# Moving the step-scaled SSD input `xd` from the Vector engine to the Scalar engine, with new ordering around bank `cx`

A Trainium2 kernel in raw Bass, reviewed for correctness before it was run.

## The reference

~~~python
import numpy as np
import jax
import jax.numpy as jnp
def _softmax(x, axis=-1):
    return jax.nn.softmax(x, axis=axis)
def _gelu(x):
    return jax.nn.gelu(x, approximate=True)
def _silu(x):
    return jax.nn.silu(x)
def _sigmoid(x):
    return jax.nn.sigmoid(x)
def _layernorm(x, axis=-1, eps=1e-05):
    m = jnp.mean(x, axis=axis, keepdims=True)
    v = jnp.var(x, axis=axis, keepdims=True)
    return (x - m) / jnp.sqrt(v + eps)
def _scatter_add(tgt, idx, src, axis=0):
    return tgt.at[idx].add(src)
def _segment_sum(src, seg, n):
    return jax.ops.segment_sum(src, seg, n)
kernel_name = 'mk_lm_tower_d1_tok_ids768_r4_43e9fb'
def setup_inputs(seed: int=0):
    np.random.seed(seed)
    _w = jnp.asarray
    def _rec_inputs():
        import jax
        import jax.numpy as jnp
        _rk = jax.random.key(seed)
        x = jax.random.randint(jax.random.fold_in(_rk, 1), (64, 128), 0, 12564, jnp.int32)
        return x
    x = _rec_inputs()
    def _L0_tok_setup():
        import jax, jax.numpy as jnp
        import numpy as np
        VOCAB = 50257
        DIM = 192
        BATCH = 8
        SEQ = 1024
        QMAX = 127.0
        EPS = 1e-08
        key = jax.random.key(seed)
        k_ids, k_w = jax.random.split(key)
        input_ids = jax.random.randint(k_ids, (BATCH, SEQ), 0, VOCAB, dtype=jnp.int64)
        weight = jax.random.normal(k_w, (VOCAB, DIM), dtype=jnp.float32) * 0.02
        return {'input': input_ids, 'weight': weight}
    _L0_tok_all = _L0_tok_setup()
    _L0_tok_in = {k: v for k, v in _L0_tok_all.items() if k in ('weight',)}
    del _L0_tok_all
    def _L0_attn_setup():
        import jax, jax.numpy as jnp
        import numpy as np
        B_SZ, SEQ = (2, 1024)
        D_MODEL, D_STATE, D_CONV, HEADDIM = (192, 128, 4, 64)
        D_INNER = 384
        NHEADS = D_INNER // HEADDIM
        D_XBC = D_INNER + 2 * D_STATE
        D_PROJ = 2 * D_INNER + 2 * D_STATE + NHEADS
        CHUNK = 128
        EPS = 1e-05
        def segsum(x):
            T = x.shape[-1]
            xc = jnp.cumsum(x, axis=-1)
            d = xc[..., :, None] - xc[..., None, :]
            mask = jnp.tril(jnp.ones((T, T), bool))
            return jnp.where(mask, d, -jnp.inf)
        def ssd(xd, Adt, B, C):
            b, L, H, P = xd.shape
            c, Q = (L // CHUNK, CHUNK)
            xd = xd.reshape(b, c, Q, H, P)
            Adt = Adt.reshape(b, c, Q, H).transpose(0, 3, 1, 2)
            Bc = B.reshape(b, c, Q, -1)
            Cc = C.reshape(b, c, Q, -1)
            A_cum = jnp.cumsum(Adt, axis=-1)
            Lmat = jnp.exp(segsum(Adt))
            CB = jnp.einsum('bcln,bcsn->bcls', Cc, Bc)
            Y_diag = jnp.einsum('bcls,bhcls,bcshp->bclhp', CB, Lmat, xd)
            decay_states = jnp.exp(A_cum[..., -1:] - A_cum)
            states = jnp.einsum('bcln,bhcl,bclhp->bchpn', Bc, decay_states, xd)
            A_last = A_cum[..., -1]
            decay_chunk = jnp.exp(segsum(jnp.pad(A_last, ((0, 0), (0, 0), (1, 0)))))
            states_pad = jnp.concatenate([jnp.zeros_like(states[:, :1]), states], axis=1)
            prev = jnp.einsum('bhzc,bchpn->bzhpn', decay_chunk, states_pad)[:, :-1]
            Y_off = jnp.einsum('bcln,bhcl,bchpn->bclhp', Cc, jnp.exp(A_cum), prev)
            return (Y_diag + Y_off).reshape(b, L, H, P)
        key = jax.random.key(seed)
        ks = jax.random.split(key, 10)
        feature = jax.random.normal(ks[0], (B_SZ, SEQ, D_MODEL), jnp.float32)
        in_proj_w = jax.random.normal(ks[1], (D_PROJ, D_MODEL), jnp.float32) * 0.02
        conv_w = jax.random.normal(ks[2], (D_XBC, D_CONV), jnp.float32) * 0.2
        conv_b = jax.random.normal(ks[3], (D_XBC,), jnp.float32) * 0.02
        dt_bias = jnp.log(jnp.expm1(jax.random.uniform(ks[4], (NHEADS,), jnp.float32, 0.001, 0.1)))
        A_log = jnp.log(jax.random.uniform(ks[5], (NHEADS,), jnp.float32, 1.0, 16.0))
        D = jax.random.normal(ks[6], (NHEADS,), jnp.float32) * 0.1 + 1.0
        norm_w = jnp.ones((D_INNER,), jnp.float32)
        out_proj_w = jax.random.normal(ks[7], (D_MODEL, D_INNER), jnp.float32) * 0.02
        gate1 = jnp.float32(0.6)
        return {'feature': feature, 'gate1': gate1, 'in_proj_w': in_proj_w, 'conv_w': conv_w, 'conv_b': conv_b, 'dt_bias': dt_bias, 'A_log': A_log, 'D': D, 'norm_w': norm_w, 'out_proj_w': out_proj_w}
    _L0_attn_all = _L0_attn_setup()
    _L0_attn_in = {k: v for k, v in _L0_attn_all.items() if k in ('gate1', 'in_proj_w', 'conv_w', 'conv_b', 'dt_bias', 'A_log', 'D', 'norm_w', 'out_proj_w')}
    del _L0_attn_all
    def _L0_ffn_setup():
        import jax, jax.numpy as jnp
        import numpy as np
        B, S, H, F = (4, 256, 192, 768)
        EC, EU = (4, 4)
        CAP_FACTOR = 1.0
        def _ffn(x, W1, b1, W2, b2):
            return jax.nn.gelu(x @ W1 + b1, approximate=False) @ W2 + b2
        def _expert_mix(h, route, W1, b1, W2, b2, n_exp):
            out = jnp.zeros_like(h)
            for e in range(n_exp):
                m = (route == e).astype(h.dtype)[:, None]
                out = out + m * _ffn(h, W1[e], b1[e], W2[e], b2[e])
            return out
        def _drop_mask(route, pmax, capacity):
            N = route.shape[0]
            order = jnp.lexsort((-jax.lax.stop_gradient(pmax), route))
            rs = route[order]
            starts = jnp.searchsorted(rs, rs, side='left')
            rank_sorted = jnp.arange(N) - starts
            rank = jnp.zeros((N,), jnp.int32).at[order].set(rank_sorted.astype(jnp.int32))
            return rank >= capacity
        key = jax.random.key(seed)
        ks = jax.random.split(key, 8)
        def w(k, shape, s=0.02):
            return jax.random.normal(k, shape, jnp.float32) * s
        return {'hidden_states': jax.random.normal(ks[0], (B, S, H), jnp.float32), 'Wsc': w(ks[1], (H, EC)), 'bsc': jnp.zeros((EC,), jnp.float32), 'W1c': w(ks[2], (EC, H, F)), 'b1c': jnp.zeros((EC, F), jnp.float32), 'W2c': w(ks[3], (EC, F, H)), 'b2c': jnp.zeros((EC, H), jnp.float32), 'Wsu': w(ks[4], (H, EU)), 'bsu': jnp.zeros((EU,), jnp.float32), 'W1u': w(ks[5], (EU, H, F)), 'b1u': jnp.zeros((EU, F), jnp.float32), 'W2u': w(ks[6], (EU, F, H)), 'b2u': jnp.zeros((EU, H), jnp.float32)}
    _L0_ffn_all = _L0_ffn_setup()
    _L0_ffn_in = {k: v for k, v in _L0_ffn_all.items() if k in ('Wsc', 'bsc', 'W1c', 'b1c', 'W2c', 'b2c', 'Wsu', 'bsu', 'W1u', 'b1u', 'W2u', 'b2u')}
    del _L0_ffn_all
    return {'x': x, 'L0_tok_weight': _L0_tok_in['weight'], 'L0_attn_gate1': _L0_attn_in['gate1'], 'L0_attn_in_proj_w': _L0_attn_in['in_proj_w'], 'L0_attn_conv_w': _L0_attn_in['conv_w'], 'L0_attn_conv_b': _L0_attn_in['conv_b'], 'L0_attn_dt_bias': _L0_attn_in['dt_bias'], 'L0_attn_A_log': _L0_attn_in['A_log'], 'L0_attn_D': _L0_attn_in['D'], 'L0_attn_norm_w': _L0_attn_in['norm_w'], 'L0_attn_out_proj_w': _L0_attn_in['out_proj_w'], 'L0_ffn_Wsc': _L0_ffn_in['Wsc'], 'L0_ffn_bsc': _L0_ffn_in['bsc'], 'L0_ffn_W1c': _L0_ffn_in['W1c'], 'L0_ffn_b1c': _L0_ffn_in['b1c'], 'L0_ffn_W2c': _L0_ffn_in['W2c'], 'L0_ffn_b2c': _L0_ffn_in['b2c'], 'L0_ffn_Wsu': _L0_ffn_in['Wsu'], 'L0_ffn_bsu': _L0_ffn_in['bsu'], 'L0_ffn_W1u': _L0_ffn_in['W1u'], 'L0_ffn_b1u': _L0_ffn_in['b1u'], 'L0_ffn_W2u': _L0_ffn_in['W2u'], 'L0_ffn_b2u': _L0_ffn_in['b2u']}
def reference(x, L0_tok_weight, L0_attn_gate1, L0_attn_in_proj_w, L0_attn_conv_w, L0_attn_conv_b, L0_attn_dt_bias, L0_attn_A_log, L0_attn_D, L0_attn_norm_w, L0_attn_out_proj_w, L0_ffn_Wsc, L0_ffn_bsc, L0_ffn_W1c, L0_ffn_b1c, L0_ffn_W2c, L0_ffn_b2c, L0_ffn_Wsu, L0_ffn_bsu, L0_ffn_W1u, L0_ffn_b1u, L0_ffn_W2u, L0_ffn_b2u):
    import jax
    import jax.numpy as jnp
    def _L0_tok_ref(input, weight):
        import jax, jax.numpy as jnp
        import numpy as np
        VOCAB = 50257
        DIM = 192
        BATCH = 8
        SEQ = 1024
        QMAX = 127.0
        EPS = 1e-08
        scale = jnp.max(jnp.abs(weight), axis=-1, keepdims=True) / QMAX
        scale = jnp.maximum(scale, EPS)
        qw = jnp.clip(jnp.round(weight / scale), -QMAX, QMAX) * scale
        return qw[input]
    def _L0_attn_ref(feature, gate1, in_proj_w, conv_w, conv_b, dt_bias, A_log, D, norm_w, out_proj_w):
        import jax, jax.numpy as jnp
        import numpy as np
        B_SZ, SEQ = (2, 1024)
        D_MODEL, D_STATE, D_CONV, HEADDIM = (192, 128, 4, 64)
        D_INNER = 384
        NHEADS = D_INNER // HEADDIM
        D_XBC = D_INNER + 2 * D_STATE
        D_PROJ = 2 * D_INNER + 2 * D_STATE + NHEADS
        CHUNK = 128
        EPS = 1e-05
        def segsum(x):
            T = x.shape[-1]
            xc = jnp.cumsum(x, axis=-1)
            d = xc[..., :, None] - xc[..., None, :]
            mask = jnp.tril(jnp.ones((T, T), bool))
            return jnp.where(mask, d, -jnp.inf)
        def ssd(xd, Adt, B, C):
            b, L, H, P = xd.shape
            c, Q = (L // CHUNK, CHUNK)
            xd = xd.reshape(b, c, Q, H, P)
            Adt = Adt.reshape(b, c, Q, H).transpose(0, 3, 1, 2)
            Bc = B.reshape(b, c, Q, -1)
            Cc = C.reshape(b, c, Q, -1)
            A_cum = jnp.cumsum(Adt, axis=-1)
            Lmat = jnp.exp(segsum(Adt))
            CB = jnp.einsum('bcln,bcsn->bcls', Cc, Bc)
            Y_diag = jnp.einsum('bcls,bhcls,bcshp->bclhp', CB, Lmat, xd)
            decay_states = jnp.exp(A_cum[..., -1:] - A_cum)
            states = jnp.einsum('bcln,bhcl,bclhp->bchpn', Bc, decay_states, xd)
            A_last = A_cum[..., -1]
            decay_chunk = jnp.exp(segsum(jnp.pad(A_last, ((0, 0), (0, 0), (1, 0)))))
            states_pad = jnp.concatenate([jnp.zeros_like(states[:, :1]), states], axis=1)
            prev = jnp.einsum('bhzc,bchpn->bzhpn', decay_chunk, states_pad)[:, :-1]
            Y_off = jnp.einsum('bcln,bhcl,bchpn->bclhp', Cc, jnp.exp(A_cum), prev)
            return (Y_diag + Y_off).reshape(b, L, H, P)
        b, L, _ = feature.shape
        zxbcdt = feature @ in_proj_w.T
        z = zxbcdt[..., :D_INNER]
        xBC = zxbcdt[..., D_INNER:D_INNER + D_XBC]
        dt = jax.nn.softplus(zxbcdt[..., -NHEADS:] + dt_bias)
        xp = jnp.pad(xBC, ((0, 0), (D_CONV - 1, 0), (0, 0)))
        xconv = sum((conv_w[:, k] * xp[:, k:k + L, :] for k in range(D_CONV))) + conv_b
        xBC = jax.nn.silu(xconv)
        x = xBC[..., :D_INNER].reshape(b, L, NHEADS, HEADDIM)
        Bm = xBC[..., D_INNER:D_INNER + D_STATE]
        Cm = xBC[..., D_INNER + D_STATE:]
        A = -jnp.exp(A_log)
        y = ssd(x * dt[..., None], dt * A, Bm, Cm) + D[:, None] * x
        y = y.reshape(b, L, D_INNER)
        y = y * jax.nn.silu(z)
        y = y * jax.lax.rsqrt(jnp.mean(y * y, axis=-1, keepdims=True) + EPS) * norm_w
        out = y @ out_proj_w.T
        return jax.nn.sigmoid(gate1) * out + feature
    def _L0_ffn_ref(hidden_states, Wsc, bsc, W1c, b1c, W2c, b2c, Wsu, bsu, W1u, b1u, W2u, b2u):
        import jax, jax.numpy as jnp
        import numpy as np
        B, S, H, F = (4, 256, 192, 768)
        EC, EU = (4, 4)
        CAP_FACTOR = 1.0
        def _ffn(x, W1, b1, W2, b2):
            return jax.nn.gelu(x @ W1 + b1, approximate=False) @ W2 + b2
        def _expert_mix(h, route, W1, b1, W2, b2, n_exp):
            out = jnp.zeros_like(h)
            for e in range(n_exp):
                m = (route == e).astype(h.dtype)[:, None]
                out = out + m * _ffn(h, W1[e], b1[e], W2[e], b2[e])
            return out
        def _drop_mask(route, pmax, capacity):
            N = route.shape[0]
            order = jnp.lexsort((-jax.lax.stop_gradient(pmax), route))
            rs = route[order]
            starts = jnp.searchsorted(rs, rs, side='left')
            rank_sorted = jnp.arange(N) - starts
            rank = jnp.zeros((N,), jnp.int32).at[order].set(rank_sorted.astype(jnp.int32))
            return rank >= capacity
        shp = hidden_states.shape
        h = hidden_states.reshape(-1, shp[-1])
        N = h.shape[0]
        capacity = int(CAP_FACTOR * N / EC)
        pc = jax.nn.softmax(h @ Wsc + bsc, axis=-1)
        pmax_c = jnp.max(pc, axis=-1)
        route_c = jnp.argmax(pc, axis=-1)
        dropped = _drop_mask(route_c, pmax_c, capacity)
        scale_c = (pmax_c / jax.lax.stop_gradient(pmax_c))[:, None]
        common = _expert_mix(h, route_c, W1c, b1c, W2c, b2c, EC) * scale_c
        pu = jax.nn.softmax(h @ Wsu + bsu, axis=-1)
        pmax_u = jnp.max(pu, axis=-1)
        route_u = jnp.argmax(pu, axis=-1)
        scale_u = (pmax_u / jax.lax.stop_gradient(pmax_u))[:, None]
        unique = _expert_mix(h, route_u, W1u, b1u, W2u, b2u, EU) * scale_u
        out = common + dropped[:, None].astype(h.dtype) * unique
        return out.reshape(shp)
    h = _L0_tok_ref(x, L0_tok_weight)
    h = h + _L0_attn_ref(_layernorm(h, axis=-1), L0_attn_gate1, L0_attn_in_proj_w, L0_attn_conv_w, L0_attn_conv_b, L0_attn_dt_bias, L0_attn_A_log, L0_attn_D, L0_attn_norm_w, L0_attn_out_proj_w)
    h = h + _L0_ffn_ref(_layernorm(h, axis=-1), L0_ffn_Wsc, L0_ffn_bsc, L0_ffn_W1c, L0_ffn_b1c, L0_ffn_W2c, L0_ffn_b2c, L0_ffn_Wsu, L0_ffn_bsu, L0_ffn_W1u, L0_ffn_b1u, L0_ffn_W2u, L0_ffn_b2u)
    return h
_drawn_inputs = setup_inputs
def setup_inputs(seed=0):
    import zlib
    import numpy as np
    out = dict(_drawn_inputs(seed))
    spreads = {'L0_attn_norm_w': (1.0, 0.2),
     'L0_ffn_bsc': (0.0, 0.1),
     'L0_ffn_b1c': (0.0, 0.286),
     'L0_ffn_b2c': (0.0, 0.1),
     'L0_ffn_bsu': (0.0, 0.467),
     'L0_ffn_b1u': (0.0, 0.791),
     'L0_ffn_b2u': (0.0, 0.1)}
    factors = {'L0_attn_dt_bias': 8.0, 'L0_attn_A_log': 8.0}
    for name, (base, spread) in spreads.items():
        noise = np.random.default_rng([zlib.crc32(name.encode()), seed]).standard_normal(out[name].shape)
        drawn = base * np.exp(spread * noise) if base else spread * noise
        out[name] = jnp.asarray(drawn.astype(out[name].dtype))
    for name, factor in factors.items():
        out[name] = (out[name] * factor).astype(out[name].dtype)
    return out
~~~

## The kernel before

This version passed the check below.

Parts that the change does not touch are left out, as marked.

~~~python
from contextlib import ExitStack
import concourse.bass as bass
from concourse import mybir
F32 = mybir.dt.float32
I32 = mybir.dt.int32
BF16 = mybir.dt.bfloat16
ALU = mybir.AluOpType
ACT = mybir.ActivationFunctionType
AX = mybir.AxisListType
ds = bass.ds
P = 128
SEQS, L = 64, 128
NT = SEQS * L
D = 192
DB = D - P
GS = 4
NG = SEQS // GS
GL = GS * L
INNER, STATE, TAPS, HD = 384, 128, 4, 64
HEADS = INNER // HD
XBC = INNER + 2 * STATE
XT, ZT = XBC // P, INNER // P
PROJ = 2 * INNER + 2 * STATE + HEADS
F = 768
FC = F // P
FH = F // 2
NE = 4
CAP = NT // NE
LIST = NT
NLIST = NE * LIST + 2 * P
LINE = 16
DUMMY = NT
UT = 2
TL = UT * P
TT = tuple((n // TL + NE + 1) // 2 for n in (NT, NT - CAP))
LEAST = (NT // (2 * TL), 1)
BITS = 28
R8, MSR, DTR = 0, 2 * NE, 2 * NE + 1
RANKS = 4
PER = 3
SEARCH = BITS // (2 * PER)
EARLY = 8
FIRST = 2
LISTING = FIRST + SEARCH + 2
LIST_V = (4, 4)
LIST_T = SEQS // sum(LIST_V)
CREDIT = 1
BATCHES = NG // 2 + 1
LAST_SSD = NG + 1
KNOWN = 6
KNOWN_ROWS = GL * (2 * KNOWN - 1)
SW = 32
MAGIC = 12582912.0
QMAX, QEPS, LNEPS = 127.0, 1e-8, 1e-5
NO_SLOT = 40000.0
HPB = HEADS // 2
SIDE = DTR + HEADS
SERIES = (2.0, 0.666663159, 0.400248537, 0.279614188, 0.281746573)
ROWS = 32
STEPS = dict(norm=3, quant=2, clip=3, tap=10, soft=9, ssd=4, h1=2, pick1=1, pick2=8, find=6)
# ... lines 61 to 96 left out
def build(nc, A, out):
    with ExitStack() as ctx:
        def sb(name, shape, dt=F32, c=ctx):
            return c.enter_context(nc.sbuf_tensor(name, shape, dt))
        def sem(name):
            return ctx.enter_context(nc.semaphore(name))
        def bank(name):
            return ctx.enter_context(nc.psum_tensor(name, [P, 512], F32))
        hr_dram = nc.dram_tensor("hr_dram", [NT + P, 2 * D], F32, kind="Internal").ap()
        list_c = nc.dram_tensor("list_c", [NLIST, LINE], I32, kind="Internal").ap()
        list_u = nc.dram_tensor("list_u", [NLIST, LINE], I32, kind="Internal").ap()
# ... lines 108 to 144 left out
        rows_s, rows_t = sb("rows_s", [P, 2, HPB, P], c=a), sb("rows_t", [P, P], c=a)
        dec = sb("dec", [P, 2, HEADS, P], c=a)
        mix = sb("mix", [P, 2, HEADS, P], c=a)
        cbm = sb("cbm", [P, P], c=a)
        xd = sb("xd", [P, 2, INNER], c=a)
        wo = sb("wo", [P, ZT, D], c=a)
        nw, dskip = sb("nw", [P, ZT], c=a), sb("dskip", [P, ZT], c=a)
        nega = sb("nega", [P, HEADS], c=a)
        gate = sb("gate", [P, 1], c=a)
        wr_a, wr_b = sb("wr_a", [P, SW], c=a), sb("wr_b", [DB, SW], c=a)
# ... lines 155 to 160 left out
        rstd1, more1, shift1, minus1, var1 = (sb(n, [P, 2, GS], c=a) for n in ("rstd1", "more1", "shift1", "minus1", "var1"))
        dab, dtu = (sb(n, [P, 2, GS, HEADS], c=a) for n in ("dab", "dtu"))
        sd = sb("sd", [P, 2, GS, SIDE], c=a)
        dts = sb("dts", [P, 2, GS, HEADS], c=a)
        sp1, sp2, sp3 = (sb(n, [P, GS, HEADS], c=a) for n in ("sp1", "sp2", "sp3"))
        drep = sb("drep", [P, P], c=a)
        seg_c = sb("seg_c", [P, 2 * HPB + 4], c=a)
# ... lines 168 to 195 left out
        NC = NE * SEQS + NE
# ... lines 197 to 200 left out
        b1s_u, b2s_u = sb("b1s_u", [P, NE * FC]), sb("b2s_u", [P, NE * D])
        tp, mm0, mm1, sg0, sg1, cx, yb, misc = (bank(n) for n in ("tp", "mm0", "mm1", "sg0", "sg1", "cx", "yb", "misc"))
        mm = [mm0, mm1]
        def tile_bank(g, m):
            return (mm0, mm1, sg0, sg1, cx, yb, mm0, mm1)[m] if g == 0 else mm[m % 2]
        hid, outp = ((mm0, mm1), (sg0, sg1)), (cx, yb)
        PFC, OUTC = 0, 128
        s_ids, s_wa, s_wc, s_wu, s_fill = sem("token_ids"), sem("weights_a"), sem("weights_c"), sem("weights_u"), sem("lists_filled")
# ... lines 209 to 219 left out
        s_side, s_sdc, s_sdt = sem("side_products"), sem("side_copied"), sem("side_transposed")
        s_ct, s_rows, s_sg, s_e, s_cx, s_xd, s_m, s_yp, s_yd, s_y2 = (sem(n) for n in (
            "step_sums", "step_sum_rows", "seg_sums", "decays", "cb_and_x", "xd_s", "mixed", "y_product", "y_read", "y_gated"))
        s_sq, s_sd, s_rs, s_o, s_h1, s_ve2, s_rstd2, s_xn2 = (sem(n) for n in (
            "y_squared", "side_values", "rms", "out_product", "h1_s", "stats2", "rstd2_s", "xn2_s"))
# ... lines 225 to 228 left out
        c_pool = sem("pool_chain")
        ch = {n: sem(f"chain_{n}") for n in STEPS}
        s_cmp, s_cnt, s_tab, s_slot = sem("compared"), sem("counted"), sem("tiles_listed"), sem("slots_found")
        s_su = [sem(f"listed_u{p}") for p in range(2)]
        s_dts, s_free = sem("dt_values"), sem("stage_a_done")
        s_ru = sem("step_sum_row")
        s_early = sem("early_units_listed")
# ... lines 236 to 317 left out
        def _(sp):
# ... lines 319 to 339 left out
            def emptied(list_, half):
                rows = slice(half * (P // 2), (half + 1) * (P // 2))
                return sp.dma_start(list_.rearrange("(p q n) o -> p q (n o)", p=P, n=NLIST // P // 2)[rows, :, :],
                                    fill[rows, :].unsqueeze(1).broadcast_to([P // 2, 2, NLIST // P * LINE // 2]))
            for p in range(2):
                emptied(list_c, p).then_inc(s_fill, 16)
# ... lines 346 to 356 left out
        def _(pool):
# ... lines 358 to 386 left out
            def norm1(g):
                p, norm_link = g % 2, Chain(pool, ch["norm"], g, STEPS["norm"])
                pool.wait_ge(s_ve, g + 1)
                nc.gpsimd.tensor_scalar(minus1[:, p, :], mv1[:, :, 0], -1.0, None, ALU.mult)
# ... lines 391 to 399 left out
            def body(t, g1, g2, g3, g4, g5):
                def spread_rows(q):
                    if g2 is None:
                        return
                    pool.wait_ge(s_ru, g2 + 1)
                    nc.gpsimd.tensor_tensor(rows_s[:, q, :, :], rows_u[:, :].unsqueeze(1).broadcast_to([P, HPB, P]),
                                            seg_c[:, q * HPB:(q + 1) * HPB].unsqueeze(2).broadcast_to([P, HPB, P]),
                                            ALU.mult).then_inc(s_rows, 1)
                def gate_y(j):
# ... lines 409 to 548 left out
                    gather_unit(1, i, 0, i + before[0])
                    scatter_unit(1, i + before[0] - 2)
                    common_landed()
                    gather_out(0, i + before[0] - 1)
                    gather_unit(1, i, 1, i + before[0])
                    gather_out(1, i + before[0] - 1)
                    scatter_unit(0, i + before[0] - 1)
            n = before[0] + n1
            scatter_unit(1, n - 2)
            common_landed()
            for v in range(2):
                gather_out(v, n - 1)
            for v in range(2):
                scatter_unit(v, n - 1)
            for v in range(2):
                wait_apart(pool, f_s[v], 16 * UT * n, marks_pool)
        @block.scalar
        def _(act):
            act.wait_ge(s_const, 1)
            nc.scalar.activation(rows_t[:, 0:1], ones[:, 0:1], ACT.Exp)
            def rounded(g):
                act.wait_ge(s_q, g + 1)
                wait(act, s_hx, g)
                for j in range(GS):
                    last = nc.scalar.activation(h0[:, j, :], gath[:, g % 2, j, :], ACT.Identity, bias=magic[:, 0:1],
                                                scale=q1[:, 2, j:j + 1])
                last.then_inc(s_rd, 1)
            def body(t, g1, g2, g3, g4, g5):
                def decays(j):
                    if g3 is None:
                        return
                    act.wait_ge(s_sg, GS * g3 + j + 1)
                    wait(act, s_m, GS * g3 + j - 1)
                    for n, bank_ in enumerate((sg0, sg1)):
                        last = nc.scalar.activation(dec[:, j % 2, HPB * n:HPB * (n + 1), :],
                                                    bank_[:, 0:HPB * P].rearrange("p (h s) -> p h s", h=HPB), ACT.Exp)
                    last.then_inc(s_e, 1)
                def start(m):
                    if g2 is None:
                        return
                    p = g2 % 2
                    if m == 0:
                        wait(act, s_yd, GS * (g2 - 1))
                    elif m == XT:
                        wait(act, s_y2, GS * (g2 - 1))
                    act.wait_ge(s_mm, (XT + ZT) * g2 + m + 1)
                    if m < XT:
                        nc.scalar.activation(xbc[:, p, m, :], tile_bank(g2, m)[:, :], ACT.Identity, bias=cb[:, m:m + 1],
                                             scale=cw[:, m, TAPS - 1:TAPS]).then_inc(s_ci, 1)
                    elif m == XT:
                        nc.scalar.copy(zs[:, p, m - XT, :], tile_bank(g2, m)[:, :]).then_inc(s_zc, 1)
                    else:
                        nc.scalar.activation(zs[:, p, m - XT, :], tile_bank(g2, m)[:, :], ACT.Silu).then_inc(s_zc, 1)
                def silus():
                    if g2 is None:
                        return
                    p = g2 % 2
                    act.wait_ge(s_cv, XT * (g2 + 1))
                    nc.scalar.activation(xbc[:, p, :, :], xbc[:, p, :, :], ACT.Silu).then_inc(s_xbc, 1)
                    act.wait_ge(s_zc, ZT * g2 + 1)
                    nc.scalar.activation(zs[:, p, 0, :], zs[:, p, 0, :], ACT.Silu).then_inc(s_z, 1)
                def sum_rows():
                    if g2 is None:
                        return
                    act.wait_ge(s_ct, g2 + 1)
                    sums_ = sg1[:, HPB * P:(HPB + 1) * P]
                    at = 2 * HPB
                    nc.scalar.activation(rows_t[:, :], sums_, ACT.Identity, bias=seg_c[:, at + 1:at + 2],
                                         scale=seg_c[:, at:at + 1])
                    nc.scalar.activation(rows_u[:, :], sums_, ACT.Identity, bias=seg_c[:, at + 3:at + 4],
                                         scale=seg_c[:, at + 2:at + 3]).then_inc(s_ru, 1)
                def normed():
                    if g1 is None:
                        return
                    act.wait_ge(s_rs1, g1 + 1)
                    wait(act, s_tr1, 2 * g1)
                    for j in range(GS):
                        last = nc.scalar.activation(xn[:, j, :], h0[:, j, :], ACT.Identity, bias=shift1[:, g1 % 2, j:j + 1],
                                                    scale=rstd1[:, g1 % 2, j:j + 1])
                    last.then_inc(s_xn, 1)
                def with_rest():
# ... lines 630 to 632 left out
                    for j in range(GS):
                        last = nc.scalar.activation(hx[:, g1 % 4, j, :], h0[:, j, :], ACT.Identity,
                                                    bias=shift1[:, g1 % 2, j:j + 1], scale=more1[:, g1 % 2, j:j + 1])
                    last.then_inc(s_hx, 1)
                def normed2():
# ... lines 638 to 641 left out
                    for j in range(GS):
                        last = nc.scalar.activation(hr[:, p, j, D:2 * D], hr[:, p, j, 0:D], ACT.Identity,
                                                    bias=shift2[:, j:j + 1], scale=rstd2[:, j:j + 1])
                    last.then_inc(s_xn2, 1)
                def squares():
# ... lines 647 to 652 left out
                    rows = (P, DB)[half]
                    if g is None:
                        return
                    if k == 2:
                        act.wait_ge(s_tr2, 2 * g + half + 1)
                        wait(act, s_side, side_turns(t))
                        nc.scalar.copy((x2t_a, x2t_b)[half][:, :], tp[0:rows, :]).then_inc(s_x2t, 1)
                    else:
                        act.wait_ge(s_tr1, 2 * g + half + 1)
                        wait(act, s_mm, (XT + ZT) * (g - 1))
                        for r in ((0,), (0, DB))[half]:
                            last = nc.scalar.copy((xt_a, xt_b)[half][r:r + rows, g % 2, :], tp[0:rows, :])
                        last.then_inc(s_xt, 1)
                def copy_side():
                    n = side_turns(t)
                    if n is None:
                        return
                    act.wait_ge(s_side, n + 1)
                    wait(act, s_sdt, n)
                    nc.scalar.activation(side_s[:, :], tp[:, 0:P], ACT.Identity, bias=side_c[:, 0:1],
                                         scale=side_c[:, 1:2]).then_inc(s_sdc, 1)
                def exp_steps():
                    if g2 is None:
                        return
                    act.wait_ge(s_dab, g2 + 1)
                    nc.scalar.activation(dtu[:, g2 % 2, :, :], dab[:, g2 % 2, :, :], ACT.Exp, scale=-1.0).then_inc(s_u, 1)
                def exp_logits():
                    if batch(g5) is None:
                        return
                    b, first = batch(g5)
                    n = GS * (g5 + 1 - first)
                    act.wait_ge(s_d, CREDIT + b + 1)
                    wait(act, s_oh, CREDIT + b)
                    nc.scalar.activation(el[:, 0:n, :, :], dl[:, 0:n, :, :], ACT.Exp).then_inc(s_el, 1)
                if t > LAST_SSD:
                    return normed2, squares, from_tp, copy_side, exp_logits
                if t == LAST_SSD:
                    decays(0)
                    decays(1)
                    normed2()
                    squares()
                    from_tp(g5, 2, 0)
                    decays(2)
                    from_tp(g5, 2, 1)
                    decays(3)
                    copy_side()
                    return
                decays(0)
                start(0)
                start(1)
                decays(1)
                normed2()
                squares()
                from_tp(g5, 2, 0)
                start(2)
                start(3)
                from_tp(g5, 2, 1)
                decays(2)
                normed()
                copy_side()
                start(4)
                exp_steps()
                start(5)
                exp_logits()
                if t == 1:
                    from_tp(g1, 1, 0)
                    decays(3)
                    with_rest()
                    rounded(t + 1)
                    start(6)
                    start(7)
                    sum_rows()
                    silus()
                    from_tp(g1, 1, 1)
                else:
                    with_rest()
                    from_tp(g1, 1, 0)
                    decays(3)
                    silus()
                    if t + 1 < NG:
                        rounded(t + 1)
                    sum_rows()
                    start(6)
                    start(7)
                    from_tp(g1, 1, 1)
            rounded(0)
            act.wait_ge(s_wa, n_wa)
            nc.scalar.activation(nega[:, :], nega[:, :], ACT.Exp).then_inc(s_pe_, 1)
            nc.scalar.activation(gate[:, :], gate[:, :], ACT.Exp, scale=-1.0).then_inc(s_sig, 1)
            pipeline(body)
            before = [0]
            def copy_x(unit):
                act.wait_ge(f_t, unit + 1)
                nc.scalar.copy(fx_a[:, :], tp[:, 0:TL])
                for n in range(2):
                    last = nc.scalar.copy(fx_b[n * DB:(n + 1) * DB, :], tp[0:DB, TL:2 * TL])
                last.then_inc(f_x, 1)
            def gelus(m, i, v, unit):
                b1_ = (b1s, b1s_u)[m]
                e = act.value_load(turn_of[m][0:1, 1, ds(2 * i + v, 1)], min_val=0, max_val=NE - 1)
                for step, chunks in enumerate(((0, 1, 3, 4), (2, 5))):
                    wait_apart(act, f_m1, 2 * unit + step + 1, marks_act)
                    for k in chunks:
                        n, c = k // 3, k % 3
                        last = nc.scalar.activation(ht[:, v, k, :], hid[n][c // 2][:, c % 2 * TL:(c % 2 + 1) * TL],
                                                    ACT.Gelu, bias=b1_[:, ds(e * FC + k, 1)])
                    last.then_inc(f_ge, 1)
            def unit_body(m, i, v, turn_):
                unit = 2 * turn_ + v
                if not (isinstance(unit, int) and unit < 1):
                    gelus(*unit_back(m, i, v, before[0], 1), unit - 1)
                copy_x(unit)
            act.wait_ge(s_early, 1)
            act.wait_ge(s_wc, n_w)
            copy_x(0)
            normed2, squares, from_tp, copy_side, exp_logits = body(NG + 2, *groups(NG + 2))
# ... lines 769 to 797 left out
            before[0] = turns(act, 0, NE + 4, 0, unit_body)
            act.wait_ge(s_tab, 2)
            act.wait_ge(s_wu, n_w)
            turn(1, 0, before[0], unit_body)
            n = turns(act, 1, 1, before[0], unit_body)
            gelus(1, n - 1, 1, 2 * (before[0] + n) - 1)
        @block.tensor
        def _(pe):
            mmul = nc.tensor.matmul
            pe.wait_ge(s_const, 1)
            pe.wait_ge(s_wa, n_wa)
            pe.wait_ge(s_prep, 1)
            def body(t, g1, g2, g3, g4, g5):
                def cap(v):
                    return min(v, NG)
                def seg(j):
                    if g3 is None:
                        return
                    pe.wait_ge(s_rows, 2 * g3 + 1 + j // 2)
                    wait(pe, s_e, GS * g3 + j)
                    for b, bank_ in enumerate((sg0, sg1)):
                        r = (2 * (j % 2) + b) * ROWS
                        last = mmul(bank_[:, 0:HPB * P], rows_t[r:r + ROWS, :], rows_s[r:r + ROWS, j // 2, :, :],
                                    start=True, stop=True)
                    last.then_inc(s_sg, 1)
                def step_sums():
                    if g2 is None:
                        return
                    pe.wait_ge(s_dt, g2 + 1)
                    wait(pe, s_e, GS * g2)
                    mmul(sg1[:, HPB * P:(HPB + 1) * P], drep[:, :], le[:, :], start=True, stop=True).then_inc(s_ct, 1)
                def cbx(j):
                    if g3 is None:
                        return
                    p, js = g3 % 2, slice(j * L, (j + 1) * L)
                    pe.wait_ge(s_xbc, g3 + 1)
                    wait(pe, s_xd, GS * g3 + j)
                    mmul(cx[:, 0:P], xbc[:, p, ZT, js], xbc[:, p, ZT + 1, js], start=True, stop=True)
                    for c in range(ZT):
                        last = nc.tensor.transpose(cx[:, (c + 1) * P:(c + 2) * P], xbc[:, p, c, js], ident[:, :])
                    last.then_inc(s_cx, 1)
                def y(j):
                    if g3 is None:
                        return
                    pe.wait_ge(s_m, GS * g3 + j + 1)
                    wait(pe, s_yd, GS * g3 + j)
                    for h in range(HEADS):
                        r = (h % 2) * HD
                        last = mmul(yb[r:r + HD, (h // 2) * P:(h // 2 + 1) * P], xd[:, j % 2, h * HD:(h + 1) * HD],
                                    mix[:, j % 2, h, :], start=True, stop=True)
                    last.then_inc(s_yp, 1)
                def side():
                    if side_turns(t) is None:
                        return
                    parts = []
                    if g2 is not None:
                        parts += [(wd_a[:, :], xt_a[:, g2 % 2, :]), (wd_b[:, :], xt_b[0:DB, g2 % 2, :])]
                    if g4 is not None:
                        pe.wait_ge(s_sq, g4 + 1)
                        parts += [(wq[:, :], ysq[:, c, :]) for c in range(ZT)]
                    if g5 is not None:
                        pe.wait_ge(s_x2t, CREDIT + 2 * g5 + 2)
                        parts += [(wr_a[:, :], x2t_a[:, :]), (wr_b[:, :], x2t_b[:, :])]
                    for n, (weights_, rows) in enumerate(parts):
                        for j in range(GS):
                            last = mmul(tp[j * SW:(j + 1) * SW, 0:P], weights_, rows[:, j * L:(j + 1) * L],
                                        start=(n == 0), stop=(n == len(parts) - 1))
                    last.then_inc(s_side, 1)
                def side_back():
                    n = side_turns(t)
                    if n is None:
                        return
                    pe.wait_ge(s_sdc, n + 1)
                    wait(pe, s_sd, n)
                    wait(pe, s_h1, 2 * cap(t - 3))
                    if t >= 5:
                        pe.wait_ge(s_dest, CREDIT + batches(t - 5))
                    nc.tensor.transpose(misc[:, 0:P], side_s[:, :], ident[:, :]).then_inc(s_sdt, 1)
                def project(m):
                    if g2 is None:
                        return
                    p = g2 % 2
                    if m < 2:
# ... lines 881 to 929 left out
                def prefixes():
# ... lines 931 to 943 left out
                    for j in range(n - 1):
                        mmul(misc[:, PFC + (j + 1) * NE:PFC + n * NE], ones[:, :],
                             oh[:, j, 0, :].unsqueeze(1).broadcast_to([P, n - 1 - j, NE]), start=False, stop=False)
                    mmul(misc[:, PFC:PFC + n * NE], ones[:, :], acc[:, :].unsqueeze(1).broadcast_to([P, n, NE]),
                         start=False, stop=True).then_inc(s_pf, 1)
                if t > LAST_SSD:
# ... lines 950 to 1076 left out
            out_product(1)
            pe.wait_ge(s_xd, GS * NG)
            pe.wait_ge(s_yd, GS * NG)
            unit_out(0, 0, 0, 0, nothing)
# ... lines 1081 to 1108 left out
        def _(dve):
# ... lines 1110 to 1128 left out
            def quantise(g):
                p, link = g % 2, Chain(dve, ch["quant"], g, STEPS["quant"])
                dve.wait_ge(s_gath[p], 64 * (g // 2 + 1))
                link(v.tensor_reduce(q1[:, 0, :], gath[:, p, :, :], AX.X, ALU.max, apply_absolute_value=True))
# ... lines 1133 to 1137 left out
            def clip(g):
                p, link = g % 2, Chain(dve, ch["clip"], g, STEPS["clip"])
                dve.wait_ge(s_rd, g + 1)
                link(ts(h0[:, :, :], h0[:, :, :], MAGIC, QMAX, ALU.subtract, ALU.min))
# ... lines 1142 to 1155 left out
            def body(t, g1, g2, g3, g4, g5):
                chains = {n: Chain(dve, ch[n], g, STEPS[n]) for n, g in (
                    ("soft", g2), ("tap", g2), ("ssd", g3), ("h1", g4)) if g is not None}
                b5, first5 = batch(g5) or (None, None)
                n5 = 0 if b5 is None else GS * (g5 + 1 - first5)
                slot = (t + 1) % 2
                if b5 is not None:
                    chains.update({n: Chain(dve, ch[n], b5, STEPS[n]) for n in ("pick1", "pick2")})
                r8 = lambda t_: t_[:, 0:n5, :, :].rearrange("p j r e -> p (j r) e")
                b8 = lambda t_: t_[:, 0:n5, :].rearrange("p j r -> p (j r)").unsqueeze(2).broadcast_to([P, n5 * 2, NE])
                def side_read():
                    n = side_turns(t)
# ... lines 1168 to 1174 left out
                def steps_abs():
                    if g2 is None:
                        return
                    stt(out=dab[:, g2 % 2, :, :], in0=sd[:, slot, :, DTR:DTR + HEADS], scalar=-1.0,
                        in1=sd[:, slot, :, DTR:DTR + HEADS],
                        op0=ALU.mult, op1=ALU.max).then_inc(s_dab, 1)
                def softplus():
# ... lines 1182 to 1193 left out
                    link(stt(out=S3, in0=S3, scalar=SERIES[0], in1=S1, op0=ALU.add, op1=ALU.mult))
                    stt(out=dts[:, p, :, :], in0=sd[:, slot, :, DTR:DTR + HEADS], scalar=0.0, in1=S3,
                        op0=ALU.max, op1=ALU.add).then_inc(s_dts, 1)
                    link.end()
                    dve.wait_ge(s_dts, g2 + 1)
                    wait(dve, s_ct, g2)
                    for jj in range(2):
                        for rep in range(2):
                            to = drep[:, :].rearrange("p (q b r) -> p q b r", q=2, b=2)
                            r = 2 * HPB * jj + HPB * rep
                            last = tt(to[:, :, :, r:r + HPB],
                                      dts[:, p, 2 * jj:2 * jj + 2, :].rearrange("p q (b h) -> p q b h", b=2),
                                      nega[:, :].rearrange("p (b h) -> p b h", b=2).unsqueeze(1).broadcast_to([P, 2, 2, HPB]),
                                      ALU.mult)
                    last.then_inc(s_dt, 1)
                def conv(m):
                    if g2 is None:
                        return
                    p, link = g2 % 2, chains["tap"]
                    dve.wait_ge(s_ci, XT * g2 + m + 1)
                    src = tile_bank(g2, m)[:, :].rearrange("p (j t) -> p j t", j=GS)
                    dst_ = xbc[:, p, m, :].rearrange("p (j t) -> p j t", j=GS)
                    for back in range(1, TAPS):
                        ins = stt(out=dst_[:, :, back:L], in0=src[:, :, 0:L - back],
                                  scalar=cw[:, m, TAPS - 1 - back:TAPS - back], in1=dst_[:, :, back:L],
                                  op0=ALU.mult, op1=ALU.add)
                        if back < TAPS - 1:
                            link(ins)
                    ins.then_inc(s_cv, 1)
                def weights(j):
                    if g3 is None:
                        return
                    p, link = g3 % 2, chains["ssd"]
                    dve.wait_ge(s_cx, GS * g3 + j + 1)
                    wait(dve, s_m, GS * g3 + j)
                    link(tt(cbm[:, :], cx[:, 0:P], le[:, :], ALU.mult))
                    wait(dve, s_yp, GS * g3 + j - 1)
                    tt(xd[:, j % 2, :].rearrange("p (h n) -> p h n", h=HEADS),
                       cx[:, P:4 * P].rearrange("p (h n) -> p h n", h=HEADS),
                       dts[:, p, j, :].unsqueeze(2).broadcast_to([P, HEADS, HD]), ALU.mult).then_inc(s_xd, 1)
                    dve.wait_ge(s_e, GS * g3 + j + 1)
                    stt(out=mix[:, j % 2, :, :], in0=dec[:, j % 2, :, :], scalar=1.0,
                        in1=cbm[:, :].unsqueeze(1).broadcast_to([P, HEADS, P]), op0=ALU.min, op1=ALU.mult).then_inc(s_m, 1)
                def y(j):
                    if g3 is None:
                        return
                    p, js = g3 % 2, slice(j * L, (j + 1) * L)
                    if j == 0:
                        wait(dve, s_o, 2 * (g3 - 1))
                    dve.wait_ge(s_yp, GS * g3 + j + 1)
                    for c in range(ZT):
                        last = stt(out=ybuf[:, p, c, js], in0=xbc[:, p, c, js], scalar=dskip[:, c:c + 1],
                                   in1=yb[:, c * P:(c + 1) * P], op0=ALU.mult, op1=ALU.add)
                    last.then_inc(s_yd, 1)
                def residual(q):
                    if g4 is None:
                        return
                    p = g4 % 2
                    if q == 0:
                        dve.wait_ge(s_rs, g4 + 1)
                        dve.wait_ge(s_hx, g4 + 1)
                        wait(dve, s_st[p], CREDIT + 16 * (g4 // 2))
                    dve.wait_ge(s_o, 2 * g4 + q + 1)
                    for j in range(2):
                        last = stt(out=hr[:, p, 2 * q + j, 0:D], in0=misc[:, OUTC + j * D:OUTC + (j + 1) * D],
                                   scalar=rs[:, 2 * q + j:2 * q + j + 1], in1=hx[:, g4 % 4, 2 * q + j, :],
                                   op0=ALU.mult, op1=ALU.add)
                    last.then_inc(s_h1, 1)
                def stats2():
                    if g4 is None:
                        return
                    dve.wait_ge(s_h1, 2 * g4 + 2)
                    wait(dve, s_xn2, g4)
                    norm_stats(lambda j: hr[:, g4 % 2, j, 0:D], st2, mv2, minus2[:, :], var2[:, :],
                               chains["h1"]).then_inc(s_ve2, 1)
                    chains["h1"].end()
                def logits():
# ... lines 1271 to 1277 left out
                    link(v.tensor_reduce(m8[:, 0:n5, :], lg, AX.X, ALU.max))
                    tt(dl[:, 0:n5, :, :], lg, m8[:, 0:n5, :].unsqueeze(3).broadcast_to([P, n5, 2, NE]),
                       ALU.subtract).then_inc(s_d, 1)
                    link.end()
                def pick():
# ... lines 1283 to 1290 left out
                    link(tt(r8(pk), r8(el), b8(e8), ALU.is_equal))
                    link(tt(r8(pk), r8(pk), w4[:, :].unsqueeze(1).broadcast_to([P, n5 * 2, NE]), ALU.mult))
                    link(v.tensor_reduce(m8[:, 0:n5, :], pk[:, 0:n5, :, :], AX.X, ALU.max))
                    link(tt(r8(oh), r8(pk), b8(m8), ALU.is_equal))
# ... lines 1295 to 1318 left out
                if t == LAST_SSD:
# ... lines 1320 to 1331 left out
                    stats2()
                    chains["ssd"].end()
                    return
                weights(0)
# ... lines 1336 to 1359 left out
                places()
                for n in ("tap", "ssd"):
                    if n in chains:
                        chains[n].end()
# ... lines 1364 to 1435 left out
            by_e = lambda t_: t_[:, :, :].rearrange("p b e -> p e b")
            confb = conf[:, :].unsqueeze(1).broadcast_to([P, NE, SEQS])
            eb = lambda t_: t_[:, :].unsqueeze(2).broadcast_to([P, NE, SEQS])
            cnt = lambda t_: t_[:, 0:NE * SEQS].rearrange("p (e b) -> p e b", e=NE)
            counts = cnt(misc)
            def search(t):
                link = Chain(dve, ch["find"], t, STEPS["find"])
                dve.wait_ge(s_cnt, t + 1)
                link(v.tensor_reduce(tot[:, :], counts, AX.X, ALU.add))
# ... lines 1445 to 1466 left out
            def dropped():
# ... lines 1468 to 1473 left out
                step_on(v.tensor_reduce(drop[:, :], tmp[:, :, :].rearrange("p e b -> p b e"), AX.X, ALU.add))
                step_on(tt(cmp_[:, :, :], by_e(ohu), drop[:, :].unsqueeze(1).broadcast_to([P, NE, SEQS]), ALU.mult))
                for e in range(NE):
                    last = v.tensor_tensor_scan(out=scn[:, e, :], data0=cmp_[:, e, :], data1=zero[:, :],
# ... lines 1478 to 1490 left out
            def rest(m, i, v, turn_):
# ... lines 1492 to 1497 left out
                tt(res[:, v, :, :], xg[:, v, :, 0:D] if m == 0 else og[:, v, :, :],
                   (b2s, b2s_u)[m][:, ds(e * D, D)].unsqueeze(1).broadcast_to([P, UT, D]), ALU.add).then_inc(f_r, 1)
            def finish_tiles(v, turn_):
                unit = 2 * turn_ + v
# ... lines 1502 to 1595 left out
_INS = ["x_t", "table", "w_in", "conv_w", "conv_b", "a_log", "d_skip", "norm_w", "gate", "w_out",
        "w_route", "w_dt", "w_sq", "side_c", "seg_c", "w4", "iota", "base_e", "w1c", "w2c", "b1c", "b2c", "w1u", "w2u", "b1u", "b2u"]
def kernel(x, L0_tok_weight, L0_attn_gate1, L0_attn_in_proj_w, L0_attn_conv_w, L0_attn_conv_b, L0_attn_dt_bias,
# ... lines 1599 to 1603 left out
    def rows(v):
        return np.broadcast_to(np.asarray(v).reshape(1, -1), (P, np.asarray(v).size))
    def zeros(shape):
        return np.zeros(shape, np.float32)
# ... lines 1608 to 1617 left out
    a = {
        "x_t": np.asarray(x).T, "table": L0_tok_weight, "w_in": np.asarray(L0_attn_in_proj_w).T, "conv_w": L0_attn_conv_w,
        "conv_b": np.asarray(L0_attn_conv_b).reshape(XT, P).T, "a_log": rows(L0_attn_A_log),
        "d_skip": np.repeat(np.asarray(L0_attn_D), HD).reshape(ZT, P).T, "norm_w": np.asarray(L0_attn_norm_w).reshape(ZT, P).T,
        "gate": rows(L0_attn_gate1), "w_out": np.asarray(L0_attn_out_proj_w).T,
        "w_route": columns((R8, np.concatenate([L0_ffn_Wsc, L0_ffn_Wsu], axis=1)), (MSR, zeros((D, SW - MSR)))),
        "w_dt": columns((R8, zeros((D, DTR))), (DTR, np.asarray(L0_attn_in_proj_w).T[:, PROJ - HEADS:]),
                        (DTR + HEADS, zeros((D, SW - DTR - HEADS)))),
        "w_sq": columns((R8, zeros((P, MSR))), (MSR, np.ones((P, 1), np.float32)), (DTR, zeros((P, SW - DTR)))),
        "side_c": np.stack([
            np.tile(np.concatenate([L0_ffn_bsc, L0_ffn_bsu, np.full(1, LNEPS, np.float32), L0_attn_dt_bias,
                                    zeros(SW - DTR - HEADS)]), GS),
            np.tile(np.concatenate([np.ones(MSR, np.float32), np.full(1, 1.0 / INNER, np.float32),
                                    np.ones(SW - DTR, np.float32)]), GS)], axis=1),
        "seg_c": sum_rows(),
        "w4": np.broadcast_to(np.arange(NE, 0, -1, dtype=np.float32), (P, NE)),
        "iota": np.arange(2 * TT[0] + 2, dtype=np.float32).reshape(1, 2 * TT[0] + 2),
        "base_e": (np.arange(NE) * LIST).astype(np.float32).reshape(1, NE),
# ... lines 1636 to 1640 left out
    for name in _INS:
        arrays[f"in_{name}_dram"] = np.ascontiguousarray(a[name])
        args[name] = nc.dram_tensor(f"in_{name}_dram", arrays[f"in_{name}_dram"].shape,
                                    mybir.dt.from_np(arrays[f"in_{name}_dram"].dtype), kind="ExternalInput").ap()
    out = nc.dram_tensor("out_0_dram", (SEQS, L, D), F32, kind="ExternalOutput").ap()
# ... lines 1646 to 1649 left out
~~~

## The change

The Vector engine carries much of the SSD stage, so the multiplication of the transposed x by the step sizes is taken out of its `weights(j)`. A new Scalar-engine step, `steps_in(j)`, reads the three transposed tiles from bank `cx` and writes `xd`, one activation per head with `dts` as the per-partition scale. The Tensor engine gains two waits. One stops it rewriting `cx` before the Vector engine has formed `cbm`, and the other stops it multiplying by `xd` before the Scalar engine has written it.

~~~diff
--- before.py
+++ after.py
@@ -582,8 +582,18 @@
                     for n, bank_ in enumerate((sg0, sg1)):
                         last = nc.scalar.activation(dec[:, j % 2, HPB * n:HPB * (n + 1), :],
                                                     bank_[:, 0:HPB * P].rearrange("p (h s) -> p h s", h=HPB), ACT.Exp)
                     last.then_inc(s_e, 1)
+                def steps_in(j):
+                    if g3 is None:
+                        return
+                    act.wait_ge(s_cx, GS * g3 + j + 1)
+                    act.wait_ge(s_dts, g3 + 1)
+                    wait(act, s_yp, GS * g3 + j - 1)
+                    for h in range(HEADS):
+                        last = nc.scalar.activation(xd[:, j % 2, h * HD:(h + 1) * HD], cx[:, P + h * HD:P + (h + 1) * HD],
+                                                    ACT.Copy, scale=dts[:, g3 % 2, j, h:h + 1])
+                    last.then_inc(s_xd, 1)
                 def start(m):
                     if g2 is None:
                         return
                     p = g2 % 2
@@ -686,31 +696,38 @@
                     nc.scalar.activation(el[:, 0:n, :, :], dl[:, 0:n, :, :], ACT.Exp).then_inc(s_el, 1)
                 if t > LAST_SSD:
                     return normed2, squares, from_tp, copy_side, exp_logits
                 if t == LAST_SSD:
+                    steps_in(0)
                     decays(0)
                     decays(1)
+                    steps_in(1)
                     normed2()
                     squares()
+                    decays(2)
+                    steps_in(2)
                     from_tp(g5, 2, 0)
-                    decays(2)
                     from_tp(g5, 2, 1)
                     decays(3)
                     copy_side()
+                    steps_in(3)
                     return
+                steps_in(0)
                 decays(0)
                 start(0)
                 start(1)
                 decays(1)
                 normed2()
+                steps_in(1)
                 squares()
                 from_tp(g5, 2, 0)
                 start(2)
                 start(3)
                 from_tp(g5, 2, 1)
                 decays(2)
                 normed()
                 copy_side()
+                steps_in(2)
                 start(4)
                 exp_steps()
                 start(5)
                 exp_logits()
@@ -727,8 +744,9 @@
                 else:
                     with_rest()
                     from_tp(g1, 1, 0)
                     decays(3)
+                    steps_in(3)
                     silus()
                     if t + 1 < NG:
                         rounded(t + 1)
                     sum_rows()
@@ -831,16 +849,18 @@
                         return
                     p, js = g3 % 2, slice(j * L, (j + 1) * L)
                     pe.wait_ge(s_xbc, g3 + 1)
                     wait(pe, s_xd, GS * g3 + j)
+                    wait(pe, ch["ssd"], STEPS["ssd"] * g3 + j)
                     mmul(cx[:, 0:P], xbc[:, p, ZT, js], xbc[:, p, ZT + 1, js], start=True, stop=True)
                     for c in range(ZT):
                         last = nc.tensor.transpose(cx[:, (c + 1) * P:(c + 2) * P], xbc[:, p, c, js], ident[:, :])
                     last.then_inc(s_cx, 1)
                 def y(j):
                     if g3 is None:
                         return
                     pe.wait_ge(s_m, GS * g3 + j + 1)
+                    pe.wait_ge(s_xd, GS * g3 + j + 1)
                     wait(pe, s_yd, GS * g3 + j)
                     for h in range(HEADS):
                         r = (h % 2) * HD
                         last = mmul(yb[r:r + HD, (h // 2) * P:(h // 2 + 1) * P], xd[:, j % 2, h * HD:(h + 1) * HD],
@@ -1227,11 +1247,8 @@
                     dve.wait_ge(s_cx, GS * g3 + j + 1)
                     wait(dve, s_m, GS * g3 + j)
                     link(tt(cbm[:, :], cx[:, 0:P], le[:, :], ALU.mult))
                     wait(dve, s_yp, GS * g3 + j - 1)
-                    tt(xd[:, j % 2, :].rearrange("p (h n) -> p h n", h=HEADS),
-                       cx[:, P:4 * P].rearrange("p (h n) -> p h n", h=HEADS),
-                       dts[:, p, j, :].unsqueeze(2).broadcast_to([P, HEADS, HD]), ALU.mult).then_inc(s_xd, 1)
                     dve.wait_ge(s_e, GS * g3 + j + 1)
                     stt(out=mix[:, j % 2, :, :], in0=dec[:, j % 2, :, :], scalar=1.0,
                         in1=cbm[:, :].unsqueeze(1).broadcast_to([P, HEADS, P]), op0=ALU.min, op1=ALU.mult).then_inc(s_m, 1)
                 def y(j):
~~~

## The check

The check is the build for the chip, then a run in the instruction-level simulator with its race detector on. The run must end, and the outputs must be finite and agree with the reference within bounds. The ways it can end:

A. it passes
B. a data race: two accesses to the same memory (SBUF, PSUM or DRAM) that nothing orders, a PSUM bank conflict among them
C. a semaphore race: a wait that different increments can meet, or an increment or clear that is not ordered with a wait and can change what the wait sees
D. deadlock or hang: instructions wait on each other for ever, whether the build finds the cycle, the simulator stops, or the run times out
E. NaN or inf turns up in an output or on the way
F. wrong values: finite, but they differ from the reference by more than the check allows
G. a read of memory that was never written or still holds another tile's data, or an access out of bounds
H. the build refuses the kernel: no space, an operand or instruction that the hardware rules do not allow, or a check of the builder such as low-precision accumulation
I. the chip stops the program with an error

## The review, before the run

**Bank `cx`, readers.** The Tensor engine fills `cx[:, 0:P]` with the C·B product and `cx[:, P:4P]` with three transposes, then raises `s_cx` once.
- Before the change, the Vector engine alone read both parts, one after the other.
- Now the Vector engine runs `link(tt(cbm[:, :], cx[:, 0:P], le[:, :], ALU.mult))` after `dve.wait_ge(s_cx, GS * g3 + j + 1)`.
- The Scalar engine runs six activations on `cx[:, P + h * HD:...]` after `act.wait_ge(s_cx, GS * g3 + j + 1)`, the same semaphore at the same value.
- The Scalar engine's other waits are `s_dts` for this group and `s_yp` at `GS * g3 + j - 1`. Neither follows `cbm(j)`. The Vector engine does not wait on `s_xd`.

So both engines may read one 2 KiB bank over all 128 partitions at once, in each of the 64 (g3, j) turns. The columns are disjoint, but the bank and quadrants are the same. The Trainium skill's page "PSUM — Partial Sum Buffer" counts a Scalar read against a Vector read there as a collision, even at different columns.

The rest of the visible kernel avoids this. `tp` and the `hid` banks are read by the Scalar engine, and `yb` (after group 0) and `misc` by the Vector engine. The projection tiles are handed from one engine to the other by `s_ci`. An order such as a Scalar wait on `ch["ssd"]` at `STEPS["ssd"] * g3 + j + 1` is missing. This is the place that deserves the least trust; what remains open is whether the detector counts two reads.

**Bank `cx`, rewriting.** `cbx(j)` waits for `s_xd` at 4·g3+j and for `ch["ssd"]` at 4·g3+j. `weights(j)` has one link and `STEPS["ssd"]` is 4, so that value means `cbm` of turn j−1 is done. Safe. The later reuse for `unit_out` waits for `s_xd` and `s_yd` at `GS * NG`. Safe.

**`xd`.** It has two slots by `j % 2`. The Scalar engine waits for `s_yp` at 4·g3+j−1, which means product j−2 has been read. The Tensor engine's `y(j)` now has `pe.wait_ge(s_xd, GS * g3 + j + 1)`. Safe.

**`dts`.** The write is covered by `s_dts`. The slot is rewritten two groups later by `softplus`. The Scalar read for j=3 leads to `s_xd`, then Tensor `y(3)`, then `s_yp`, then Vector `y(3)`, which precedes that `softplus`. Safe.

**Counts.** `s_xd` still rises once per j, 64 in all, now from one engine only. The `t == 1` branch has no `steps_in(3)`, but `LAST_SSD = NG + 1` points to g3 = t−2, so g3 is None there and nothing is lost. `ch["ssd"]` is raised only by the Vector engine. No wait is ambiguous.

**Deadlock.** The Scalar queue now stops for `cbx(j)` and for product j−2.
- `steps_in(0)` stands before `decays(0)`, so the Tensor engine must issue `cbx(0)` before `seg(1)`, which waits for `decays(0)`.
- `steps_in(2)` before `start(4)` needs `cbx(2)` ahead of the projection that reuses that bank.
- In the last SSD turn `steps_in(3)` follows `copy_side()`, so `side()` must precede `y(3)`.

The Tensor engine's call order is not shown. `weights(0)` opening the Vector body supports an early `cbx(0)`. The reordered last turn suggests the order was traced, but some risk stays.

**Numerics and legality.** Copy with a [P, 1] scale computes the same product in fp32. The six slices of 64 columns cover 384. Nothing is read before it is written.

Chances: A 27%, B 48%, C 2%, D 17%, E 0.5%, F 2%, G 1%, H 2%, I 0.5%.

Forecast: B.

## The result

The version failed with a data race.

~~~text
PsumBankConflict: PSUM bank conflict (core 0): Activation READ(cx) and the earlier DVE READ(cx) both use PSUM bank 5, partitions 0-31, and nothing orders them: the earlier instruction is DVE instruction #78 and engine Activation is only synchronized with DVE instructions through #67. Two engines may not access one 2048-byte PSUM bank within the same 32-partition quadrant at the same time, reads included and whether or not their bytes overlap (here partitions 0-127 on DVE and 0-127 on Activation): the bank is one single-ported RAM per partition and the hardware does not arbitrate. On trn2 the NEFF runs to completion and NRT reports TRAINIUM_NC_ERROR_TYPE_PSUM_COLLISION (NRT_EXEC_COMPLETED_WITH_ERR, code 1004), a colliding read can return corrupted data and a colliding Activation or DVE write is mostly dropped; measured for every pairing of a PE write, an Activation read or write and a DVE read or write in one block, clean across quadrants and across banks. Order the two with a semaphore wait, or put them on different banks. (neuron-cc's scheduler fences such pairs, in a pass concourse does not run; Tile serializes the accesses to each PSUM bank.)
Prior Instruction I-11065 : DVE TensorTensor wait:S[cb_and_x]>=1 out=[dt.float32@cbm_set:[[128, 128], [1, 128]]] in=[dt.float32@cx_set:[[512, 128], [1, 128]], dt.float32@le_set:[[128, 128], [1, 128]]] op=AluOpType.mult  update:S[chain_ssd]++1
Current Instruction I-2940 : ACT Activation wait:S[dt_values]>=1 out=[dt.float32@xd_set:[[768, 128], [1, 64]]] in=[dt.float32@cx_set+128:[[512, 128], [1, 64]], 0, dt.float32@dts_set:[[48, 128], [1, 1]], 0] func=ActivationFunctionType.Copy 
~~~

## The repair

A later version passed the same check. Against the failing version:

~~~diff
--- before.py
+++ after.py
@@ -580,19 +580,19 @@
                     act.wait_ge(s_sg, GS * g3 + j + 1)
                     wait(act, s_m, GS * g3 + j - 1)
                     for n, bank_ in enumerate((sg0, sg1)):
                         last = nc.scalar.activation(dec[:, j % 2, HPB * n:HPB * (n + 1), :],
                                                     bank_[:, 0:HPB * P].rearrange("p (h s) -> p h s", h=HPB), ACT.Exp)
                     last.then_inc(s_e, 1)
                 def steps_in(j):
                     if g3 is None:
                         return
-                    act.wait_ge(s_cx, GS * g3 + j + 1)
+                    act.wait_ge(ch["ssd"], STEPS["ssd"] * g3 + j + 1)
                     act.wait_ge(s_dts, g3 + 1)
                     wait(act, s_yp, GS * g3 + j - 1)
                     for h in range(HEADS):
                         last = nc.scalar.activation(xd[:, j % 2, h * HD:(h + 1) * HD], cx[:, P + h * HD:P + (h + 1) * HD],
                                                     ACT.Copy, scale=dts[:, g3 % 2, j, h:h + 1])
                     last.then_inc(s_xd, 1)
                 def start(m):
                     if g2 is None:
                         return
~~~

## Why

**The fault.** In the earlier kernel the Vector engine was the only reader of bank `cx` in the SSD stage. It read `cx[:, 0:P]` for `cbm` and then `cx[:, P:4 * P]` for `xd`, in its own queue. The change gives the second read to the Scalar engine and gates it with the same semaphore value as the first:

- Vector: `dve.wait_ge(s_cx, GS * g3 + j + 1)`, then `link(tt(cbm[:, :], cx[:, 0:P], le[:, :], ALU.mult))`.
- Scalar, in `steps_in(j)`: `act.wait_ge(s_cx, GS * g3 + j + 1)`, then six activations on `cx[:, P + h * HD:P + (h + 1) * HD]`.

One increment by the last transpose of `cbx(j)` opens both gates. The Scalar engine's other two waits do not help. `s_dts` is raised in `softplus`, which the Vector engine runs for that group one pipeline turn before its `cbm` reads. `s_yp` at `GS * g3 + j - 1` follows the product of turn j−2. On the Vector side no printed line waits for `s_xd`. So these waits put neither read of a turn before the other.

**The message.** The prior instruction waits for `S[cb_and_x]>=1`, and 4·g3 + j + 1 = 1 gives g3 = 0, j = 0. The current one waits for `S[dt_values]>=1`, again g3 = 0. It reads `cx_set+128` and names `xd_set` and `dts_set` with no offset, which is j = 0, h = 0. The conflict is therefore found at the first head of the first turn.

The Tensor engine cannot carry the order across here. Its added `wait(pe, ch["ssd"], STEPS["ssd"] * g3 + j)` has the value 0 in that turn, and in later turns it covers only `cbm(j-1)`. That fits the report that the Scalar engine is synchronized through Vector instruction #67 while `cbm` is #78. Which instruction #67 is, the message does not say.

The columns 0–127 and 128–191 do not overlap. The report is about the bank and the partition quadrant, "reads included and whether or not their bytes overlap".

**The repair.** One line changes: `act.wait_ge(ch["ssd"], STEPS["ssd"] * g3 + j + 1)` replaces the wait on `s_cx`. The chain semaphore rises once per turn, by the `cbm` multiply itself, as `update:S[chain_ssd]++1` shows. With four turns per group and `STEPS["ssd"]` of 4, the awaited value means that `cbm(j)` has completed.

Dropping the `s_cx` wait is sound. `cbm(j)` itself waited for that value, so the transposes are done when the chain reaches it.

The far side was already ordered. `cbm(j+1)` waits for `cbx(j+1)`, which waits for `s_xd` from `steps_in(j)`. All uses of the bank in a turn now stand in one line: Tensor write, Vector read, Scalar read, next Tensor write. This is a real order, so it cures the fault.

The other parts of the change stay as they were, namely the placing of `steps_in`, `pe.wait_ge(s_xd, GS * g3 + j + 1)` in `y`, and the Tensor wait on `ch["ssd"]`. They did not have to change for the run to pass. With the repair that Tensor wait adds nothing, because `s_xd` already implies the chain value.

**Not settled.** The run stopped at the first conflict, so the failing version's later turns were not seen. The waits in `steps_in` and `weights` leave the same gap in every turn; whether other waits in the Scalar queue happen to order some later turns depends on call orders that are left out. The cost of making the Scalar engine wait for `cbm` is not shown. The opposite order, with the Vector engine waiting for `s_xd`, was not run.

## On a chip

It can do harm: the Trainium skill's page "PSUM — Partial Sum Buffer" reports that a Scalar read overlapping a Vector read on one bank and quadrant raises `PSUM_COLLISION`, with status 1004, and that colliding readers mostly get wrong data, even at disjoint columns. Whether the two reads overlap in time in this kernel was not measured, though the code lets one increment release both.

## The review in hindsight

The review was right, and its deciding step was to set the two gates side by side: "the same semaphore at the same value". It then checked that "Neither follows `cbm(j)`" and that "The Vector engine does not wait on `s_xd`", which closes both directions. It did not let the disjoint columns excuse the pair. The missing order it named, a Scalar wait on `ch["ssd"]` at `STEPS["ssd"] * g3 + j + 1`, is the line of the repair.

It also kept the new Tensor wait on `ch["ssd"]` apart from the fault, as an order against rewriting `cx` and not between the two readers.

The deadlock doubt, given 17%, rested on a call order that is left out above. The repaired version keeps all the placements, makes the Scalar engine wait later, and passed, so those placements do not deadlock there.

## What to carry to other kernels

When one of two reads of a PSUM bank moves to another engine, the queue order that kept them apart is lost. Check the bank and the 32-partition quadrant, not the bytes: two reads by different engines in one bank and quadrant still need an order, even at disjoint columns. Two engines that wait for the same semaphore value are both behind the producer but are not ordered with each other by that wait. Let the second reader wait for an increment made by the first reader's own instruction. That covers the producer too if the first reader waited for all of the producer's writes; check as well that the next write of the bank waits for the last reader.
